# A change to a kernel

A Trainium2 kernel in raw Bass. Each change is traced through the code before it is run; then its result is given, and at the end why.

## The inputs

From the reference program:

~~~python
kernel_name = 'mk_perceiver_d1_seqx_r4_9ce5fa'
~~~

The reference program's inputs, by name, type and shape:

~~~text
x: float32 [2, 256, 256]
ctx_1024: float32 [2, 4096, 256]
L0_xattn_Wq: float32 [256, 1024]
L0_xattn_bq: float32 [1024]
L0_xattn_Wk: float32 [256, 1024]
L0_xattn_bk: float32 [1024]
L0_xattn_Wv: float32 [256, 1024]
L0_xattn_bv: float32 [1024]
L0_xattn_Wo: float32 [1024, 256]
L0_xattn_bo: float32 [256]
L0_attn_W_q: float32 [256, 256]
L0_attn_W_k: float32 [256, 256]
L0_attn_W_v: float32 [256, 256]
L0_attn_W_o: float32 [256, 256]
L0_attn_W_down_kv: float32 [256, 64]
L0_attn_W_up_k: float32 [64, 256]
L0_attn_W_up_v: float32 [64, 256]
L0_ffn_w_gate: float32 [704, 256]
L0_ffn_w_up: float32 [704, 256]
L0_ffn_w_down: float32 [256, 704]
~~~

## The kernel

This version passes the check below. Parts that the changes do not touch are left out, as marked.

~~~python
from contextlib import ExitStack
import concourse.bass as bass
from concourse import mybir
ALU = mybir.AluOpType
ACT = mybir.ActivationFunctionType
AX = mybir.AxisListType
F32 = mybir.dt.float32
F32R = mybir.dt.float32r
P = 128
def cross_attention(nc, x, ctx, Wq, bq, Wk, bk, Wv, bv, Wo, ident, y):
    B, S, D = x.shape
    CTX = ctx.shape[1]
    KT = D // P
    HD = 64
    H = Wq.shape[1] // HD
    QT = S // P
    CH = 1024
    NCH = CTX // CH
    PIECE = 512
    NP = CTX // PIECE
    PAIRS = H // 2
    STEPS = 2 * NCH
# ... lines 23 to 28 stand in the diff
    EPS = 1e-5
    assert STEPS == NP and TB * QT == 8
    with ExitStack() as st:
        def ps(name, shape):
            return st.enter_context(nc.psum_tensor(name, shape, F32))
        def tile(name, shape, dt=F32):
            return st.enter_context(nc.sbuf_tensor(name, shape, dt))
        def sem(name):
            return st.enter_context(nc.semaphore(name))
        psS = ps("psS", [P, QT, CH])
        psT = ps("psT", [P, 2, 512])
        psO = ps("psO", [P, 512])
# ... lines 41 to 67 stand in the diff
        negM = tile("negM", [P, 2 * QT])
        dif = tile("dif", [P, 2, QT, NCH])
        edif = tile("edif", [P, 2, QT, NCH])
        le = tile("le", [P, 2, QT, NCH])
        L = tile("L", [P, 2 * QT])
        rL = tile("rL", [P, 2 * QT])
        wts = tile("wts", [P, 2, QT, NCH])
        oweighed = tile("oweighed", [P, NCH, 2 * HD])
# ... lines 76 to 101 stand in the diff
            sem(n) for n in ("negM_ok", "dif_ok", "edif_ok", "le_ok", "L_ok", "rL_ok", "wts_ok"))
        post_ps, comb = sem("post_ps"), sem("comb")
        o2_ps, o2_ok, y_ps, y_ok = sem("o2_ps"), sem("o2_ok"), sem("y_ps"), sem("y_ok")
        def wait(eng, s, val):
            if isinstance(val, int) and val <= 0:
                return
            eng.wait_ge(s, val)
# ... lines 109 to 117 left out
        def piece_of(g, c, b, s):
            if s < NP - LEAD:
                return g, c, b, s + LEAD, True
            if isinstance(g, int) and c == PAIRS - 1:
                return g + 1, 0, b + 1, s + LEAD - NP, b + 1 < B
            return g + 1, c + 1, b, s + LEAD - NP, True
        def is_first(g):
# ... lines 125 to 134 stand in the diff
        def _(sp):
            sp.dma_start(y[:, :, :], x.rearrange("b (t p) d -> p (b t) d", p=P)).then_inc(s_x, 16)
            for n in range(3):
                sp.dma_start(staging[n], ctx_t[0, n]).then_inc(ctx_in[n], 16)
            def load_w(g, c):
                for k, (w, s, used) in enumerate(((Wk, raw_k, wk_ok), (Wv, raw_v, wv_ok), (Wq, raw_q, wq_ok))):
                    wait(sp, used, g * (4 if w is Wq else 2))
# ... lines 142 to 149 stand in the diff
            for half in range(2):
                sp.dma_start(bqT[half * HD:(half + 1) * HD, :], bq.rearrange("(h d) -> d h", d=HD), allow_slow_non_contiguous=True)\
                    .then_inc(s_bias, 16)
            for n in range(3, NP):
                sp.wait_ge(prep_ps, KT * (n - 2))
                sp.dma_start(staging[n % 3], ctx_t[0, n]).then_inc(ctx_in[n % 3], 16)
            def body(g, c, b):
# ... lines 157 to 159 left out
                if preps(g, b):
                    for n in range(NP):
                        sp.wait_ge(prep_ps, 2 * ((b + 1) * NP + n))
                        sp.dma_start(cst[:, :, :], ctx_t[b + 1, n]).then_inc(ctx_in[0], 16)
                wait(sp, y_ps, g)
                sp.dma_start(wo[:, :], Wo[bass.ds(c * P, P), :]).then_inc(wo_in, 16)
            pairs(sp, body)
# ... lines 167 to 173 stand in the diff
            def split_w(g, k, w_s, raw, done):
                wait(pool, raw, 16 * (g + 1))
                src = wraw[:, k, :, :]
                pool.tensor_copy(w_s[:, 0, :, :], src).then_inc(done, 1)
                wait(pool, done, 2 * g + 1)
                pool.tensor_tensor(w_s[:, 1, :, :], src, w_s[:, 0, :, :].bitcast(F32), ALU.subtract)\
                    .then_inc(done, 1)
                wait(pool, done, 2 * g + 2)
            def split_wq(g):
# ... lines 183 to 187 left out
                for twin in range(2):
                    pool.tensor_tensor(wq_s[:, 1, :, :, twin, :], src, wq_s[:, 0, :, :, 0, :].bitcast(F32),
                                       ALU.subtract).then_inc(wq_ok, 1)
                wait(pool, wq_ok, 4 * g + 4)
            def split_piece(m, slot):
                wait(pool, kraw_ok, m + 1)
                raw = kraw[:, slot % 2, :]
                pool.tensor_copy(khi[:, :], raw[:, :]).then_inc(khi_ok, 1)
                wait(pool, khi_ok, m + 1)
# ... lines 197 to 205 stand in the diff
            split_w(0, 1, wv_s, raw_v, wv_ok)
            split_wq(0)
            for m in range(LEAD):
                split_piece(m, m)
            def body(g, c, b):
                for s in range(STEPS):
                    n = g * STEPS + s
                    pg, _, _, slot, some = piece_of(g, c, b, s)
                    if s == NP - LEAD - 1 and not is_last(g):
                        wait(pool, vt_ps, n + LEAD + 1)
                        split_w(g + 1, 1, wv_s, raw_v, wv_ok)
                        wait(pool, k_ps, n + LEAD + 1)
                        split_w(g + 1, 0, wk_s, raw_k, wk_ok)
                    if s == NP - LEAD + 1 and not is_last(g):
                        wait(pool, q_ps, g + 1)
# ... lines 221 to 225 left out
        def _(pe):
            mm = pe.matmul
            def scores(n, s, qt, g):
                c, h = s // 2, s % 2
                if qt == 0:
                    if h == 0:
                        wait(pe, k_split, 4 * (n + 2))
                    if s == 0:
                        wait(pe, q_ok, 2 * (g + 1))
                wait(pe, exp_ok, 2 * (n - 1) + qt + 1)
# ... lines 236 to 243 stand in the diff
                    wait(pe, exp_ok, 2 * n + 2)
                wait(pe, pl_ok, 4 * n + t - 1)
# ... lines 246 to 252 stand in the diff
                wait(pe, pl_ok, 4 * n + t + 1)
                if t == 0:
                    wait(pe, oc_ok, n)
                if h == 0:
# ... lines 257 to 263 stand in the diff
                last.then_inc(av_ok, 1)
            def project(w_s, w_ok, pg, slot, done):
                if slot == 0:
                    wait(pe, w_ok, 2 * pg + 2)
                for i, (a, x_) in enumerate(((0, ctxT_hi), (1, ctxT_hi), (0, ctxT_lo))):
                    for kt in range(KT):
                        last = mm(psW[:, :], w_s[:, a, kt, :], x_[:, kt, slot * PIECE:(slot + 1) * PIECE],
                                  start=(i == 0 and kt == 0), stop=(i == 2 and kt == KT - 1))
                last.then_inc(done, 1)
            def turn_v():
                for k in range(KPP):
                    last = pe.transpose(psW[:, k * P:(k + 1) * P], vraw[:, k * P:(k + 1) * P], ident[:, :])
                last.then_inc(v_ps, 1)
            def project_q(g, b):
                wait(pe, wq_ok, 4 * g + 4)
                for h in range(2):
                    for i, (a, x_) in enumerate(((0, xnT_hi), (1, xnT_hi), (0, xnT_lo))):
                        for kt in range(KT):
                            last = mm(psW[:, h * S:(h + 1) * S],
                                      wq_s[:, a, kt, h, :, :].rearrange("p a d -> p (a d)"),
                                      x_[:, kt, b * S:(b + 1) * S],
                                      start=(i == 0 and kt == 0), stop=(i == 2 and kt == KT - 1))
                last.then_inc(q_ps, 1)
            def turn_ctx(arrived, count, src, kt, dst):
                wait(pe, arrived, count)
                for k in range(KPP):
                    last = pe.transpose(dst[:, k * P:(k + 1) * P], src[:, k, kt * P:(kt + 1) * P], ident[:, :])
# ... lines 291 to 297 stand in the diff
                    last = pe.transpose(psW[:, qt * P:(qt + 1) * P], on[:, qt, :], ident[:, :])
                last.then_inc(o2_ps, 1)
            def project_o(g):
                wait(pe, wo_in, 16 * (g + 1))
                for qt in range(QT):
                    last = mm(psW[:, qt * D:(qt + 1) * D], o2T[:, qt * P:(qt + 1) * P], wo[:, :],
                              start=True, stop=True)
                last.then_inc(y_ps, 1)
            pe.wait_ge(ident_ok, 1)
            for kt in range(KT):
                pe.wait_ge(xn_ok, B * QT)
# ... lines 309 to 311 left out
            for n in range(NP):
                for kt in range(KT):
                    i = KT * n + kt
                    if i == 2:
                        pe.wait_ge(xnT_l, KT)
                    wait(pe, prep_l, i - len(prep_banks) + 1)
                    turn_ctx(ctx_in[n % 3], 16 * (n // 3 + 1), staging[n % 3], kt, prep_banks[i % len(prep_banks)])
            pe.wait_ge(xnT_l, KT)
# ... lines 320 to 326 stand in the diff
                project(wk_s, wk_ok, 0, m, k_ps)
                pe.wait_ge(kraw_ok, m + 1)
                turn_v()
            pe.wait_ge(prep_l, 2 * NP)
            for qt in range(QT):
                scores(0, 0, qt, 0)
            def body(g, c, b):
                for s in range(STEPS):
                    n = g * STEPS + s
                    pg, _, _, slot, some = piece_of(g, c, b, s)
                    last_step = is_last(g) and s == STEPS - 1
                    if not last_step:
                        for qt in range(QT):
                            scores(n + 1, (s + 1) % STEPS, qt, g + 1 if s == STEPS - 1 else g)
                    turn(n, 0)
# ... lines 342 to 356 stand in the diff
                        project(wv_s, wv_ok, pg, slot, vt_ps)
                    turn(n, 2)
                    values(n, s, 0)
# ... lines 360 to 408 stand in the diff
                            turn_ctx(ctx_in[0], 16 * (3 + s + 1), cst, kt, psW)
            pairs(pe, body)
            wait(pe, oc_ok, N)
            wait(pe, y_ok, GP - 1)
            wait(pe, v_lo, N)
            for k, (h, qt) in enumerate(((0, 0), (0, 1), (1, 0), (1, 1))):
                wait(pe, comb, 8 * (GP - 1) + 2 * k - 1 if k else 0)
                post(GP - 1, h, qt)
            pe.wait_ge(comb, 8 * GP)
            turn_o(GP - 1)
            pe.wait_ge(o2_ok, GP)
            project_o(GP - 1)
        @block.scalar
        def _(act):
            def split_hi(dst, src, done):
                act.activation(dst, src, ACT.Copy).then_inc(done, 1)
            def exp(n, s, qt, g):
# ... lines 426 to 455 stand in the diff
            def p_hi(n, t):
                wait(act, t_ok, 4 * n + t + 1)
                wait(act, av_ok, 4 * n + t - TB + 1)
# ... lines 459 to 476 stand in the diff
                v_hi_(m, m)
            for qt in range(QT):
                exp(0, 0, qt, 0)
            def body(g, c, b):
                for s in range(STEPS):
                    n = g * STEPS + s
                    pg, _, _, slot, some = piece_of(g, c, b, s)
# ... lines 484 to 513 stand in the diff
                            prep_hi((b + 1) * NP + s, kt, s, psW[:, :])
            pairs(act, body)
            o2(GP - 1)
        @block.vector
        def _(dve):
            def maximum(n, s, qt, g):
                c, h = s // 2, s % 2
                wait(dve, s_ok, 2 * n + qt + 1)
                dve.tensor_reduce(negm[:, h, qt, c:c + 1], psS[:, qt, :], AX.X, ALU.max, negate=True)\
                   .then_inc(max_ok, 1)
            def p_lo(n, t):
                wait(dve, ph_ok, 4 * n + t + 1)
                dve.tensor_tensor(pT_lo[:, t, :], psT[:, t % 2, :], pT_hi[:, t, :].bitcast(F32), ALU.subtract)\
# ... lines 527 to 541 stand in the diff
                dve.tensor_tensor(ctxT_lo[:, kt, keys], src, ctxT_hi[:, kt, keys].bitcast(F32), ALU.subtract)\
                   .then_inc(prep_l, 1)
            def weigh(g):
                v4 = lambda a: a[:, :, :, :].rearrange("p h q c -> p (h q) c")
                wide = lambda a: a[:, :].unsqueeze(2).to_broadcast([P, 2 * QT, NCH])
                wait(dve, max_ok, 2 * STEPS * (g + 1))
                dve.tensor_reduce(negM[:, :], v4(negm), AX.X, ALU.min).then_inc(negM_ok, 1)
                wait(dve, negM_ok, g + 1)
                dve.tensor_tensor(v4(dif), wide(negM), v4(negm), ALU.subtract).then_inc(dif_ok, 1)
            def weigh_end(g):
# ... lines 552 to 554 left out
                wait(dve, exp_ok, 2 * STEPS * (g + 1))
                dve.tensor_tensor(v4(le), v4(edif), v4(lsum), ALU.mult).then_inc(le_ok, 1)
                wait(dve, le_ok, g + 1)
                dve.tensor_reduce(L[:, :], v4(le), AX.X, ALU.add).then_inc(L_ok, 1)
                wait(dve, L_ok, g + 1)
# ... lines 560 to 577 stand in the diff
            def add_y(g, b):
                wait(dve, y_ps, g + 1)
# ... lines 580 to 590 stand in the diff
                dve.bn_stats(bnst[:, :], y[:, r, :]).then_inc(ln_step, 1)
                wait(dve, ln_step, 2 * r + 1)
                dve.bn_aggr(mv[:, r, :], bnst[:, :]).then_inc(ln_step, 1)
            dve.wait_ge(sd_ok, 1)
            dve.reciprocal(sd[:, :], sd[:, :]).then_inc(sd_ok, 1)
            dve.wait_ge(sd_ok, 2)
            for r in range(B * QT):
                dve.tensor_scalar(xn[:, r, :], y[:, r, :], mv[:, r, 0:1], sd[:, r:r + 1], ALU.subtract, ALU.mult)\
                   .then_inc(xn_ok, 1)
            for kt in range(KT):
# ... lines 601 to 611 stand in the diff
            split_q(0)
            for m in range(LEAD):
                v_lo_(m, m)
            for qt in range(QT):
                maximum(0, 0, qt, 0)
            def body(g, c, b):
                for s in range(STEPS):
                    n = g * STEPS + s
                    _, _, _, slot, some = piece_of(g, c, b, s)
                    more = not (is_last(g) and s == STEPS - 1)
                    if s == STEPS - 1:
                        weigh(g)
                    if more:
                        if s == STEPS - 1:
                            wait(dve, dif_ok, g + 1)
                        maximum(n + 1, (s + 1) % STEPS, 0, g)
                    if s == STEPS - 1:
                        weigh_end(g)
                    p_lo(n, 0)
                    p_lo(n, 1)
# ... lines 632 to 658 stand in the diff
    D = W_q.shape[0]
    KT = D // P
    R = y.shape[1]
    QT = 2
    B = R // QT
    S = QT * P
    H = 16
    HD = D // H
# ... lines 667 to 669 left out
    EPS = 1e-5
    U = B * H
# ... lines 672 to 683 left out
    with ExitStack() as st:
        def ps(name, shape):
            return st.enter_context(nc.psum_tensor(name, shape, F32))
        def tile(name, shape, dt=F32):
            return st.enter_context(nc.sbuf_tensor(name, shape, dt))
        def sem(name):
            return st.enter_context(nc.semaphore(name))
        psP = ps("saP", [P, 2, 512])
        psS = ps("saS", [P, 2, QT, S])
        psT = ps("saT", [P, 2, KT, S])
        psO = ps("saO", [P, B, QT, D])
# ... lines 695 to 698 left out
        xn = tile("sa_xn", [P, R, D])
# ... lines 700 to 702 left out
        kT = tile("sa_kT", [P, KT, R * P])
# ... lines 704 to 711 left out
        negm = tile("sa_negm", [P, U, QT])
# ... lines 713 to 717 left out
        oT = tile("sa_oT", [P, KT, R * P])
        bnst = tile("sa_bn", [P, 6])
        mv = tile("sa_mv", [P, R, 2])
        sd = tile("sa_sd", [P, R])
        epst = tile("sa_eps", [P, 1])
# ... lines 723 to 745 left out
        wg_in, wu_in, wd_in, zero_ok = sem("ff_wg"), sem("ff_wu"), sem("ff_wd"), sem("ff_zero")
        wq, wt_ps, wt_ok = sem("ff_wq"), sem("ff_wt_ps"), sem("ff_wt_ok")
        fstat_ok, fsd_ok, fxn_ok = sem("ff_stat"), sem("ff_sdok"), sem("ff_xnok")
        chain, xq_ok, hq_ok = sem("ff_chain"), sem("ff_xq"), sem("ff_hq")
        xt_ps, xt_ok = sem("ff_xt_ps"), sem("ff_xt_ok")
        gu_ps, eg_ok, gu_free = sem("ff_gu"), sem("ff_eg"), sem("ff_gufree")
        hT_ps, hT_ok, d_ps, res_ok, stored = (sem(n) for n in ("ff_hTps", "ff_hTok", "ff_dps", "ff_res", "ff_out"))
        w_in = [sem(f"sa_w{i}") for i in range(7)]
        bo_in = sem("sa_bo_in")
        const, masks = sem("sa_const"), sem("sa_masks")
        x1_ok, stat_ok, sd_ok, xn_ok = sem("sa_x1"), sem("sa_stat"), sem("sa_sdok"), sem("sa_xnok")
        decay_a, decay_ok = sem("sa_decay_a"), sem("sa_decay_ok")
        proj_ps, proj_ok = sem("sa_proj_ps"), sem("sa_proj_ok")
        qm_ok = sem("sa_qm_ok")
        s_ok, sd_done, max_ok, exp_ok = sem("sa_s_ok"), sem("sa_sd"), sem("sa_max"), sem("sa_exp")
        t_ok, pT_ok, av_ok = sem("sa_t"), sem("sa_pTok"), sem("sa_av")
        rl_ok, on_ok, out_ps, out_ok = sem("sa_rlok"), sem("sa_on"), sem("sa_out_ps"), sem("sa_out")
        plan = [("x", 0), ("x", 1), ("kv", 0), ("kv", 1), ("q", 0), ("q", 1), ("lat", 0),
                ("k", 0), ("k", 1), ("v", 0), ("v", 1)]
        at = {key: n for n, key in enumerate(plan)}
# ... lines 766 to 778 left out
        def _(sp):
            sp.dma_start(bot[:, :], bo.rearrange("(o n) -> o n", o=1).to_broadcast([P, D])).then_inc(bo_in, 16)
# ... lines 781 to 800 left out
        def _(pool):
            pool.memset(win[:, :, FT - 1, :], 0.0).then_inc(zero_ok, 1)
            pool.memset(epst[:, :], EPS).then_inc(const, 1)
# ... lines 804 to 807 left out
            pool.affine_select(out=hm[:, :], in_=hm[:, :], compare_op=ALU.is_ge, fill=0.0, base=0,
                               pattern=[[-HD, HPT]], channel_multiplier=1).then_inc(masks, 1)
            pool.wait_ge(masks, 1)
            pool.affine_select(out=hm[:, :], in_=hm[:, :], compare_op=ALU.is_ge, fill=0.0, base=HD - 1,
                               pattern=[[HD, HPT]], channel_multiplier=-1).then_inc(masks, 1)
        @block.tensor
        def _(pe):
            mm = pe.matmul
# ... lines 816 to 845 left out
            pe.wait_ge(proj_ok, at[("x", 1)] + 1)
# ... lines 847 to 854 left out
            pe.wait_ge(proj_ok, at[("kv", 1)] + 1)
# ... lines 856 to 858 left out
            pe.wait_ge(proj_ok, at[("lat", 0)] + 1)
# ... lines 860 to 863 left out
            def scores(u):
                b, h = u // H, u % H
                if u == 0:
                    pe.wait_ge(proj_ok, at[("k", 1)] + 1)
# ... lines 868 to 875 left out
                last.then_inc(s_ok, 1)
            def turn(u):
# ... lines 878 to 884 left out
                last.then_inc(t_ok, 1)
            def values(u):
                b, h = u // H, u % H
                if u == 0:
                    pe.wait_ge(proj_ok, len(plan))
                pe.wait_ge(pT_ok, u + 1)
                for qt in range(QT):
                    for kt in range(KT):
                        last = mm(psO[:, b, qt, h * HD:(h + 1) * HD], pT[:, u % 2, kt, qt * P:(qt + 1) * P],
                                  vr[:, b * KT + kt, h * HD:(h + 1) * HD], start=(kt == 0), stop=(kt == KT - 1))
                last.then_inc(av_ok, 1)
# ... lines 896 to 986 left out
        def _(act):
            act.wait_ge(stat_ok, 2 * R)
            act.wait_ge(const, 1)
            act.activation(sd[:, :], mv[:, :, 1], ACT.Sqrt, bias=epst[:, 0:1]).then_inc(sd_ok, 1)
# ... lines 991 to 993 left out
            act.activation(rel[:, :, :], relf[:, :, :], ACT.Exp, scale=-DECAY).then_inc(decay_a, 1)
            def copy_out(key, dst, width=512, rows=P):
                n = at[key]
                act.wait_ge(proj_ps, n + 1)
                act.activation(dst, psP[0:rows, n % 2, 0:width], ACT.Copy).then_inc(proj_ok, 1)
# ... lines 999 to 1009 left out
            def weight_out(n):
# ... lines 1011 to 1018 left out
                elif n % 2 == 0:
                    act.activation(wdT[:, 0:FH, (c - 4) * P:(c - 3) * P],
                                   src[:, 0:FH * P].rearrange("p (j d) -> p j d", j=FH), ACT.Copy).then_inc(wt_ok, 1)
                else:
                    act.activation(wdT[:, FH:FT - 1, (c - 4) * P:(c - 3) * P],
                                   src[:, 0:(FH - 1) * P].rearrange("p (j d) -> p j d", j=FH - 1), ACT.Copy)
                    act.activation(wdT[0:LASTF, FT - 1, (c - 4) * P:(c - 3) * P],
                                   src[0:LASTF, (FH - 1) * P:FH * P], ACT.Copy).then_inc(wt_ok, 1)
            for u in range(U + 2):
                if turns_at(u) is not None:
                    weight_out(turns_at(u))
                if u < U:
                    b, h = u // H, u % H
                    act.wait_ge(max_ok, u + 1)
                    if u >= 2:
                        act.wait_ge(t_ok, u - 1)
                    for qt in range(QT):
                        act.activation(pr[:, u % 2, qt, :], sd_[:, u % 2, qt, :], ACT.Exp,
                                       bias=negm[:, u, qt:qt + 1], accum_out=lsum[:, b, qt, h:h + 1])\
                           .then_inc(exp_ok, 1)
                if u >= 2:
                    n = u - 2
                    act.wait_ge(t_ok, n + 1)
                    if n >= 2:
                        act.wait_ge(av_ok, n - 1)
                    act.activation(pT[:, n % 2, :, :], psT[:, n % 2, :, :], ACT.Copy).then_inc(pT_ok, 1)
            for kt in range(KT):
                act.wait_ge(out_ps, kt + 1)
                act.activation(oT[:, kt, :], psP[:, kt, :], ACT.Copy).then_inc(out_ok, 1)
            for half in range(2):
                act.wait_ge(fstat_ok, 4 * half + 4)
                act.activation(sd[:, 2 * half:2 * half + 2], mv[:, 2 * half:2 * half + 2, 1], ACT.Sqrt,
                               bias=epst[:, 0:1]).then_inc(fsd_ok, 1)
            act.wait_ge(fsd_ok, 2)
            act.activation(spare[:, :], epst[:, :], ACT.Silu)
            for half in range(2):
                act.wait_ge(xt_ps, half + 1)
                act.activation(xqT[:, :, 2 * half * P:(2 * half + 2) * P],
                               psX[:, half, :].rearrange("p (k c) -> p k c", k=KT), ACT.Copy).then_inc(xt_ok, 1)
            for r in range(R + 1):
# ... lines 1059 to 1063 left out
                if r >= 1:
                    n = r - 1
                    for half in range(2):
# ... lines 1067 to 1069 left out
                        if half == 0:
                            act.activation(hT[:, n % 2, 0:FH, :].rearrange("p a b -> p (a b)"), psX[:, 0, 0:FH * P],
                                           ACT.Copy).then_inc(hT_ok, 1)
                        else:
                            act.activation(hT[:, n % 2, FH:FT - 1, :].rearrange("p a b -> p (a b)"),
                                           psX[:, 1, 0:(FH - 1) * P], ACT.Copy)
                            act.activation(hT[0:LASTF, n % 2, FT - 1, :], psX[0:LASTF, 1, (FH - 1) * P:FH * P],
                                           ACT.Copy).then_inc(hT_ok, 1)
        @block.vector
        def _(dve):
            dve.wait_ge(bo_in, 16)
            for r in range(R):
                dve.tensor_tensor(y[:, r, :], y[:, r, :], bot[:, :], ALU.add).then_inc(x1_ok, 1)
            for r in range(R):
# ... lines 1084 to 1088 left out
                dve.bn_aggr(mv[:, r, :], bnst[:, :]).then_inc(stat_ok, 1)
            dve.wait_ge(sd_ok, 1)
            dve.reciprocal(sd[:, :], sd[:, :]).then_inc(sd_ok, 1)
            dve.wait_ge(sd_ok, 2)
# ... lines 1093 to 1096 left out
            dve.tensor_scalar(decay[:, :, :], rel[:, :, :], float(D) ** -0.5, None, ALU.mult).then_inc(decay_ok, 1)
            dve.wait_ge(masks, 2)
            for h in range(H):
                dve.wait_ge(proj_ok, at[("q", h // HPT)] + 1)
# ... lines 1101 to 1163 left out
            for half in range(2):
                dve.wait_ge(out_ps, KT + half + 1)
                rows = y[:, 2 * half:2 * half + 2, :]
# ... lines 1167 to 1219 left out
def perceiver_layer(nc, x, ctx, xWq, xbq, xWk, xbk, xWv, xbv, xWo, xbo, W_q, W_k, W_v, W_o, W_down_kv, W_up_k,
                    W_up_v, w_gate, w_up, w_down, out):
    B, S, D = x.shape
    with nc.sbuf_tensor("ident", [P, P], F32) as ident, nc.sbuf_tensor("y", [P, B * S // P, D], F32) as y:
# ... lines 1224 to 1245 left out
~~~

## The check

Each version is built for the chip and then run in the instruction-level simulator with its race detector on. The run must end, and the outputs must be finite and agree with the reference within bounds. A version can fail by a data race, a semaphore race, a deadlock, NaN or inf, wrong values, a read of memory that it has not written, or a refusal by the build. The simulator fills memory that was never written with NaN and refuses most reads of bytes that still belong to an earlier tile. The race detector takes semaphore waits and drains, with what follows from them, as order. Queue order serves between TensorE's matmuls and transposes, except in the row-tile case below; on another engine it does not order a compute instruction's write after an earlier compute instruction's read, whatever the distance. It also counts as data races, when nothing orders them, two engines on one PSUM bank and 32-partition quadrant, reads included; two matmuls from different row tiles of one tiling mode into one bank and quadrant; and two Pool instructions in which different Q7 cores both read or both write the same 16 partitions, the cores being counted from each operand's start partition. A wait on an engine's compute instruction covers its earlier compute instructions. Most reads of SBUF or PSUM bytes last written under another tensor's name are refused, padding included.

## Change 1, to the kernel above

~~~diff
--- before.py
+++ after.py
@@ -23,6 +23,9 @@
     GP = B * PAIRS
     N = GP * STEPS
     LEAD = 4
+    KRING = 3
+    VRING = 6
+    ORING = 5
     KPP = PIECE // P
     TB = CH // (2 * P)
     SCALE = float(HD) ** -0.5
@@ -41,27 +44,26 @@
         psW = ps("psW", [P, 512])
         ctxT_hi = tile("ctxT_hi", [P, KT, CTX], F32R)
         ctxT_lo = tile("ctxT_lo", [P, KT, CTX], F32R)
-        kT = tile("kT", [P, NCH, 2, 2, PIECE], F32R)
+        kT = tile("kT", [P, KRING, 2, 2, PIECE], F32R)
         khi = tile("khi", [P, PIECE], F32R)
-        v = tile("v", [P, NP, KPP, 2, 2, HD], F32R)
+        v = tile("v", [P, VRING, KPP, 2, 2, HD], F32R)
         kraw = tile("kraw", [P, 2, PIECE])
         vraw = tile("vraw", [P, PIECE])
-        prob = tile("prob", [P, QT, CH])
+        prob = tile("prob", [P, 2, QT, CH])
         pT_hi = tile("pT_hi", [P, TB, 512], F32R)
         pT_lo = tile("pT_lo", [P, TB, 512], F32R)
-        oT = tile("oT", [P, 2, NCH, S])
+        oT = tile("oT", [P, 2, ORING, S])
         wraw = tile("wraw", [P, 3, KT, P])
         wo = tile("wo", [P, D])
         wk_s = tile("wk_s", [P, 2, KT, P], F32R)
         wv_s = tile("wv_s", [P, 2, KT, P], F32R)
         wq_s = tile("wq_s", [P, 2, KT, 2, 2, HD], F32R)
-        qraw = tile("qraw", [P, 2, S])
-        q_hi = tile("q_hi", [P, 2, S], F32R)
-        q_lo = tile("q_lo", [P, 2, S], F32R)
+        q_hi = tile("q_hi", [P, 2, 2, S], F32R)
+        q_lo = tile("q_lo", [P, 2, 2, S], F32R)
         xnT_hi = tile("xnT_hi", [P, KT, B * S], F32R)
         xnT_lo = tile("xnT_lo", [P, KT, B * S], F32R)
         cst = tile("cst", [P, KPP, D])
-        staging = [cst[:, :, :], oT[:, 0, :, :], oT[:, 1, :, :]]
+        staging = [cst[:, :, :], oT[:, 0, 0:KPP, :], oT[:, 1, 0:KPP, :]]
         prep_banks = [psT[:, 0, :], psT[:, 1, :]] + [psS[:, a, b:b + 512] for a in range(QT) for b in (0, 512)]
         negm = tile("negm", [P, 2, QT, NCH])
         lsum = tile("lsum", [P, 2, QT, NCH])
@@ -76,26 +78,25 @@
         on = tile("on", [P, QT, 2 * HD])
         o2T = tile("o2T", [P, S])
         biases = tile("biases", [P, PAIRS, 4])
-        bias = tile("bias", [P, 4])
         bqT = tile("bqT", [P, H])
         bnst = tile("bnst", [P, 6])
         mv = tile("mv", [P, B * QT, 2])
         sd = tile("sd", [P, B * QT])
         epst = tile("epst", [P, 1])
-        xn = prob[:, :, :].rearrange("p a (b d) -> p (a b) d", d=D)[:, 0:B * QT, :]
+        xn = prob[:, 0, :, :].rearrange("p a (b d) -> p (a b) d", d=D)[:, 0:B * QT, :]
         s_x, s_bias, s_bo = sem("s_x"), sem("s_bias"), sem("s_bo")
         ctx_in = [sem(f"ctx_in{i}") for i in range(3)]
         khi_ok = sem("khi_ok")
         raw_k, raw_v, raw_q, wo_in = sem("raw_k"), sem("raw_v"), sem("raw_q"), sem("wo_in")
         ident_ok, const_ok = sem("ident_ok"), sem("const_ok")
         ln_step, sd_ok, xn_ok, xnT_ps, xnT_h, xnT_l = (sem(f"ln{i}") for i in range(6))
-        bq8_ok, bias_ok = sem("bq8_ok"), sem("bias_ok")
+        bq8_ok = sem("bq8_ok")
         prep_ps, prep_h, prep_l = sem("prep_ps"), sem("prep_h"), sem("prep_l")
         k_ps, v_ps, kraw_ok, k_split = sem("k_ps"), sem("v_ps"), sem("kraw_ok"), sem("k_split")
         vt_ps, vraw_ok = sem("vt_ps"), sem("vraw_ok")
         v_hi, v_lo = sem("v_hi"), sem("v_lo")
         wk_ok, wv_ok, wq_ok = sem("wk_ok"), sem("wv_ok"), sem("wq_ok")
-        q_ps, qraw_ok, q_ok = sem("q_ps"), sem("qraw_ok"), sem("q_ok")
+        q_ps, qh_ok, q_ok = sem("q_ps"), sem("qh_ok"), sem("q_ok")
         s_ok, max_ok, exp_ok = sem("s_ok"), sem("max_ok"), sem("exp_ok")
         t_ok, ph_ok, pl_ok, av_ok, oc_ok = (sem(n) for n in ("t_ok", "ph_ok", "pl_ok", "av_ok", "oc_ok"))
         negM_ok, dif_ok, edif_ok, le_ok, L_ok, rL_ok, wts_ok = (
@@ -125,10 +126,14 @@
             return isinstance(g, int) and g == 0
         def is_last(g):
             return isinstance(g, int) and g == GP - 1
+        def key_slot(m):
+            return (m // 2) % KRING
+        def out_slot(g, c):
+            return (NCH * g + c) % ORING
         def preps(g, b):
             return isinstance(g, int) and g % PAIRS == PAIRS - 1 and b + 1 < B
         def prep_at_x1(g, b, s):
-            return preps(g, b) and s not in (0, 1, STEPS - 2)
+            return preps(g, b) and s not in (0, 1, 2, 3, STEPS - 2)
         ctx_t = ctx.rearrange("b (n t p) d -> b n p t d", t=KPP, p=P)
         block = st.enter_context(nc.Block())
         @block.sync
@@ -142,8 +147,7 @@
                     sp.dma_start(wraw[:, k, :, :], w.rearrange("(t p) n -> p t n", p=P)[:, :, bass.ds(c * P, P)])\
                         .then_inc(s, 16)
             load_w(0, 0)
-            bias_loads = ((biases[:, :, 0], bk), (biases[:, 1:PAIRS, 1], bv[0:(PAIRS - 1) * P]),
-                          (biases[:, 0:1, 1], bv[(PAIRS - 1) * P:PAIRS * P]))
+            bias_loads = ((biases[:, :, 0], bk), (biases[:, :, 1], bv))
             for dst, src in bias_loads:
                 sp.dma_start(dst, src.rearrange("(a p) -> p a", p=P), allow_slow_non_contiguous=True)\
                     .then_inc(s_bias, 16)
@@ -167,7 +171,7 @@
         @block.gpsimd
         def _(pool):
             pool.memset(ident[:, :], 0.0).then_inc(const_ok, 1)
-            pool.memset(epst[:, :], EPS).then_inc(const_ok, 1)
+            pool.memset(epst[:, :], EPS / SCALE ** 2).then_inc(const_ok, 1)
             pool.wait_ge(const_ok, 2)
             pool.affine_select(out=ident[:, :], in_=ident[:, :], compare_op=ALU.not_equal, fill=1.0, base=0,
                                pattern=[[-1, P]], channel_multiplier=1).then_inc(ident_ok, 1)
@@ -197,9 +201,9 @@
                 half = slice(HD * (slot % 2), HD * (slot % 2) + HD)
                 for h in range(2):
                     own = slice(HD * h, HD * h + HD)
-                    pool.tensor_copy(kT[half, slot // 2, h, 0, :], raw[own, :])\
+                    pool.tensor_copy(kT[half, key_slot(m), h, 0, :], raw[own, :])\
                         .then_inc(k_split, 1)
-                    pool.tensor_tensor(kT[half, slot // 2, h, 1, :], raw[own, :], khi[own, :].bitcast(F32),
+                    pool.tensor_tensor(kT[half, key_slot(m), h, 1, :], raw[own, :], khi[own, :].bitcast(F32),
                                        ALU.subtract).then_inc(k_split, 1)
                 wait(pool, k_split, 4 * m + 4)
             split_w(0, 0, wk_s, raw_k, wk_ok)
@@ -236,8 +240,9 @@
                 for i, (q, part) in enumerate(((q_hi, 0), (q_lo, 0), (q_hi, 1))):
                     for half in range(2):
                         rows = slice(HD * half, HD * half + HD)
-                        last = mm(psS[:, qt, half * PIECE:(half + 1) * PIECE], q[rows, h, qt * P:(qt + 1) * P],
-                                  kT[rows, c, h, part, :], start=(i == 0), stop=(i == 2))
+                        last = mm(psS[:, qt, half * PIECE:(half + 1) * PIECE],
+                                  q[rows, g % 2, h, qt * P:(qt + 1) * P],
+                                  kT[rows, key_slot(STEPS * g + 2 * c), h, part, :], start=(i == 0), stop=(i == 2))
                 last.then_inc(s_ok, 1)
             def turn(n, t):
                 if t == 0:
@@ -246,7 +251,7 @@
                 for k in range(2):
                     for qt in range(QT):
                         last = pe.transpose(psT[:, t % 2, k * S + qt * P:k * S + qt * P + P],
-                                            prob[:, qt, (2 * t + k) * P:(2 * t + k + 1) * P], ident[:, :])
+                                            prob[:, n % 2, qt, (2 * t + k) * P:(2 * t + k + 1) * P], ident[:, :])
                 last.then_inc(t_ok, 1)
             def values(n, s, t):
                 c, h = s // 2, s % 2
@@ -257,7 +262,7 @@
                     wait(pe, v_lo, n + t // 2 + 1)
                 for k in range(2):
                     kt = 2 * t + k
-                    w = v[:, 2 * c + kt // KPP, kt % KPP, h, :, :].rearrange("p a d -> p (a d)")
+                    w = v[:, (n - n % 2 + kt // KPP) % VRING, kt % KPP, h, :, :].rearrange("p a d -> p (a d)")
                     mm(psO[:, 0:S], w, pT_hi[:, t, k * S:(k + 1) * S], start=(kt == 0), stop=False)
                     last = mm(psO[:, 0:S], w, pT_lo[:, t, k * S:(k + 1) * S], start=False,
                               stop=(kt == 2 * TB - 1))
@@ -291,7 +296,8 @@
                 last.then_inc(prep_ps, 1)
             def post(g, h, qt):
                 for c in range(NCH):
-                    last = pe.transpose(psW[:, c * P:(c + 1) * P], oT[:, h, c, qt * P:(qt + 1) * P], ident[:, :])
+                    last = pe.transpose(psW[:, c * P:(c + 1) * P], oT[:, h, out_slot(g, c), qt * P:(qt + 1) * P],
+                                        ident[:, :])
                 last.then_inc(post_ps, 1)
             def turn_o(g):
                 for qt in range(QT):
@@ -320,7 +326,7 @@
             project_q(0, 0)
             for m in range(LEAD):
                 wait(pe, prep_l, 2 * m + 2)
-                wait(pe, qraw_ok, 2)
+                wait(pe, q_ok, 2)
                 wait(pe, v_lo, m)
                 project(wv_s, wv_ok, 0, m, vt_ps)
                 pe.wait_ge(vraw_ok, m + 1)
@@ -342,15 +348,11 @@
                     turn(n, 1)
                     if preps(g, b) and s > 0:
                         wait(pe, prep_l, 2 * ((b + 1) * NP + s))
-                    elif b > 0 and isinstance(g, int) and c == 0 and s == 0:
+                    elif b > 0 and c == 0 and s == 0:
                         wait(pe, prep_l, 2 * (b + 1) * NP)
-                    elif s == 1 and not is_first(g):
-                        wait(pe, comb, 8 * (g - 1) + 3)
-                    elif s == 2 and not is_first(g):
-                        wait(pe, comb, 8 * (g - 1) + 7)
-                    elif s == 3 and not is_first(g):
+                    elif s == 5 and not is_first(g):
                         wait(pe, o2_ok, g)
-                    elif s == 4 and not is_first(g):
+                    elif s == 6 and not is_first(g):
                         wait(pe, y_ok, g)
                     if some:
                         wait(pe, v_lo, n + LEAD)
@@ -360,49 +362,42 @@
                     if some:
                         wait(pe, vraw_ok, n + LEAD + 1)
                         project(wk_s, wk_ok, pg, slot, k_ps)
-                    if s in (0, 1) and not is_first(g):
-                        wait(pe, oc_ok, (g - 1) * STEPS + 7 + s)
-                        wait(pe, kraw_ok, n + LEAD + 1)
-                        post(g - 1, s, 0)
-                    if s == STEPS - 2 and not is_last(g):
-                        wait(pe, kraw_ok, n + LEAD + 1)
-                        project_q(g + 1, b + 1 if preps(g, b) else b)
-                    if prep_at_x1(g, b, s):
-                        wait(pe, kraw_ok, n + LEAD + 1)
-                        turn_ctx(ctx_in[0], 16 * (3 + s + 1), cst, 0, psW)
                     turn(n, 3)
                     values(n, s, 1)
                     if some:
-                        if s in (0, 1) and not is_first(g):
-                            wait(pe, comb, 8 * (g - 1) + 4 * s + 1)
+                        wait(pe, kraw_ok, n + LEAD + 1)
+                    if s < 4 and not is_first(g):
+                        wait(pe, oc_ok, (g - 1) * STEPS + 7 + s // 2)
+                        post(g - 1, s // QT, s % QT)
+                    elif s == STEPS - 2 and not is_last(g):
+                        project_q(g + 1, b + 1 if preps(g, b) else b)
+                    elif prep_at_x1(g, b, s):
+                        turn_ctx(ctx_in[0], 16 * (3 + s + 1), cst, 0, psW)
+                    values(n, s, 2)
+                    if some:
+                        if s < 4 and not is_first(g):
+                            wait(pe, comb, 8 * (g - 1) + 2 * s + 1)
                         elif s == STEPS - 2:
-                            wait(pe, qraw_ok, 2 * (g + 2))
+                            wait(pe, q_ok, 2 * (g + 2))
                         elif prep_at_x1(g, b, s):
                             wait(pe, prep_l, 2 * ((b + 1) * NP + s) + 1)
+                        turn_v()
+                    values(n, s, 3)
+                    if s in (4, 5) and not is_first(g):
+                        wait(pe, v_lo, min(n + LEAD + 1, N))
+                        if s == 4:
+                            wait(pe, comb, 8 * g)
+                            turn_o(g - 1)
                         else:
-                            wait(pe, kraw_ok, n + LEAD + 1)
-                        turn_v()
-                    values(n, s, 2)
-                    values(n, s, 3)
-                    if s < 4 and not is_first(g):
-                        wait(pe, v_lo, n + LEAD + 1)
-                    if s in (0, 1) and not is_first(g):
-                        post(g - 1, s, 1)
-                    elif s == 2 and not is_first(g):
-                        wait(pe, comb, 8 * g)
-                        turn_o(g - 1)
-                    elif s == 3 and not is_first(g):
-                        wait(pe, o2_ok, g)
-                        project_o(g - 1)
+                            wait(pe, o2_ok, g)
+                            project_o(g - 1)
                     if preps(g, b):
                         for kt in range(1 if prep_at_x1(g, b, s) else 0, KT):
                             if kt and not prep_at_x1(g, b, s):
                                 wait(pe, prep_l, 2 * ((b + 1) * NP + s) + 1)
-                            elif s in (0, 1):
-                                wait(pe, comb, 8 * (g - 1) + 4 * s + 3)
-                            elif s == 2:
+                            elif s == 4:
                                 wait(pe, o2_ok, g)
-                            elif s == 3:
+                            elif s == 5:
                                 wait(pe, y_ok, g)
                             else:
                                 wait(pe, v_lo, n + LEAD + 1)
@@ -426,30 +421,28 @@
                 c, h = s // 2, s % 2
                 wait(act, max_ok, 2 * n + qt + 1)
                 if qt == 0:
-                    wait(act, t_ok, 4 * n)
+                    wait(act, t_ok, 4 * (n - 1))
                 if s == 0 and qt == 0:
                     wait(act, le_ok, g)
-                act.activation(prob[:, qt, :], psS[:, qt, :], ACT.Exp, bias=negm[:, h, qt, c:c + 1],
+                act.activation(prob[:, n % 2, qt, :], psS[:, qt, :], ACT.Exp, bias=negm[:, h, qt, c:c + 1],
                                accum_out=lsum[:, h, qt, c:c + 1]).then_inc(exp_ok, 1)
             def raw_k_(m, pg, slot):
-                if slot == 0:
-                    wait(act, bias_ok, pg + 1)
                 wait(act, k_ps, m + 1)
                 wait(act, k_split, 4 * (m - 1))
-                act.activation(kraw[:, slot % 2, :], psW[:, :], ACT.Identity, bias=bias[:, 0:1])\
+                act.activation(kraw[:, slot % 2, :], psW[:, :], ACT.Identity,
+                               bias=biases[:, pg % PAIRS, 0:1])\
                    .then_inc(kraw_ok, 1)
             def v_raw(m):
                 wait(act, vt_ps, m + 1)
                 act.activation(vraw[:, :], psW[:, :], ACT.Copy).then_inc(vraw_ok, 1)
             def v_hi_(m, slot):
                 wait(act, v_ps, m + 1)
-                split_hi(v[:, slot, :, :, 0, :], psW[:, :].rearrange("p (k h d) -> p k h d", k=KPP, h=2), v_hi)
-            def q_raw(g):
-                wait(act, bias_ok, g + 1)
+                split_hi(v[:, m % VRING, :, :, 0, :], psW[:, :].rearrange("p (k h d) -> p k h d", k=KPP, h=2), v_hi)
+            def q_high(g):
                 wait(act, q_ps, g + 1)
                 for h in range(2):
-                    act.activation(qraw[:, h, :], psW[:, h * S:(h + 1) * S], ACT.Identity, scale=SCALE,
-                                   bias=bias[:, 2 + h:3 + h]).then_inc(qraw_ok, 1)
+                    act.activation(q_hi[:, g % 2, h, :], psW[:, h * S:(h + 1) * S], ACT.Identity,
+                                   bias=biases[:, g % PAIRS, 2 + h:3 + h]).then_inc(qh_ok, 1)
             def prep_hi(count, kt, piece, src):
                 wait(act, prep_ps, 2 * count + kt + 1)
                 split_hi(ctxT_hi[:, kt, piece * PIECE:(piece + 1) * PIECE], src, prep_h)
@@ -459,18 +452,19 @@
                 split_hi(pT_hi[:, t, :], psT[:, t % 2, :], ph_ok)
             def o2(g):
                 wait(act, o2_ps, g + 1)
-                act.activation(o2T[:, :], psW[:, 0:S], ACT.Identity, bias=bias[:, 1:2])\
+                act.activation(o2T[:, :], psW[:, 0:S], ACT.Identity, bias=biases[:, g % PAIRS, 1:2])\
                    .then_inc(o2_ok, 1)
             act.wait_ge(ln_step, 2 * B * QT)
             act.wait_ge(const_ok, 2)
-            act.activation(sd[:, :], mv[:, :, 1], ACT.Sqrt, bias=epst[:, 0:1]).then_inc(sd_ok, 1)
+            act.activation(sd[:, :], mv[:, :, 1], ACT.Sqrt, scale=SCALE ** -2, bias=epst[:, 0:1]).then_inc(sd_ok, 1)
             for kt in range(KT):
                 act.wait_ge(xnT_ps, kt + 1)
                 split_hi(xnT_hi[:, kt, :], psS[:, kt, 0:B * S], xnT_h)
             for n in range(NP):
                 for kt in range(KT):
                     prep_hi(n, kt, n, prep_banks[(KT * n + kt) % len(prep_banks)])
-            q_raw(0)
+            act.wait_ge(bq8_ok, 1)
+            q_high(0)
             for m in range(LEAD):
                 v_raw(m)
                 raw_k_(m, 0, m)
@@ -484,30 +478,31 @@
                     if s == STEPS - 1:
                         wait(act, dif_ok, g + 1)
                         act.activation(edif[:, :, :, :], dif[:, :, :, :], ACT.Exp).then_inc(edif_ok, 1)
+                    more = not (is_last(g) and s == STEPS - 1)
+                    after = (n + 1, (s + 1) % STEPS)
                     p_hi(n, 0)
                     p_hi(n, 1)
                     if some:
                         v_raw(n + LEAD)
                     p_hi(n, 2)
+                    if more:
+                        exp(*after, 0, g + 1 if s == STEPS - 1 else g)
                     if some:
                         raw_k_(n + LEAD, pg, slot)
+                    p_hi(n, 3)
                     if s == STEPS - 2 and not is_last(g):
-                        q_raw(g + 1)
+                        q_high(g + 1)
                     if prep_at_x1(g, b, s):
                         prep_hi((b + 1) * NP + s, 0, s, psW[:, :])
-                    p_hi(n, 3)
+                    if more:
+                        exp(*after, 1, g + 1 if s == STEPS - 1 else g)
                     if some:
                         v_hi_(n + LEAD, slot)
-                    if not (is_last(g) and s == STEPS - 1):
-                        for qt in range(QT):
-                            exp(n + 1, (s + 1) % STEPS, qt, g + 1 if s == STEPS - 1 else g)
                     wait(act, av_ok, 4 * n + 4)
-                    if s == 0:
-                        wait(act, post_ps, 4 * g - 2)
-                    if s == 1:
-                        wait(act, post_ps, 4 * g)
-                    act.activation(oT[:, s % 2, s // 2, :], psO[:, 0:S], ACT.Copy).then_inc(oc_ok, 1)
-                    if s == 2 and not is_first(g):
+                    if s in (2, 3):
+                        wait(act, post_ps, 4 * (g - 1) + 2 * (s - 1))
+                    act.activation(oT[:, s % 2, out_slot(g, s // 2), :], psO[:, 0:S], ACT.Copy).then_inc(oc_ok, 1)
+                    if s == 4 and not is_first(g):
                         o2(g - 1)
                     if preps(g, b):
                         for kt in range(1 if prep_at_x1(g, b, s) else 0, KT):
@@ -527,15 +522,15 @@
                    .then_inc(pl_ok, 1)
             def v_lo_(m, slot):
                 wait(dve, v_hi, m + 1)
-                dve.tensor_tensor(v[:, slot, :, :, 1, :], psW[:, :].rearrange("p (k h d) -> p k h d", k=KPP, h=2),
-                                  v[:, slot, :, :, 0, :].bitcast(F32), ALU.subtract).then_inc(v_lo, 1)
+                at = m % VRING
+                dve.tensor_tensor(v[:, at, :, :, 1, :], psW[:, :].rearrange("p (k h d) -> p k h d", k=KPP, h=2),
+                                  v[:, at, :, :, 0, :].bitcast(F32), ALU.subtract).then_inc(v_lo, 1)
             def split_q(g):
-                wait(dve, qraw_ok, 2 * g + 2)
-                wait(dve, s_ok, 2 * STEPS * g)
-                dve.tensor_copy(q_hi[:, :, :], qraw[:, :, :]).then_inc(q_ok, 1)
-                wait(dve, q_ok, 2 * g + 1)
-                dve.tensor_tensor(q_lo[:, :, :], qraw[:, :, :], q_hi[:, :, :].bitcast(F32), ALU.subtract)\
-                   .then_inc(q_ok, 1)
+                for h in range(2):
+                    wait(dve, qh_ok, 2 * g + 2)
+                    dve.scalar_tensor_tensor(q_lo[:, g % 2, h, :], psW[:, h * S:(h + 1) * S],
+                                             biases[:, g % PAIRS, 2 + h:3 + h], q_hi[:, g % 2, h, :].bitcast(F32),
+                                             ALU.add, ALU.subtract).then_inc(q_ok, 1)
             def prep_lo(count, kt, piece, src):
                 wait(dve, prep_h, 2 * count + kt + 1)
                 keys = slice(piece * PIECE, (piece + 1) * PIECE)
@@ -560,18 +555,20 @@
                 dve.reciprocal(rL[:, :], L[:, :]).then_inc(rL_ok, 1)
                 wait(dve, rL_ok, g + 1)
                 dve.tensor_tensor(v4(wts), v4(edif), wide(rL), ALU.mult).then_inc(wts_ok, 1)
-            def combine(g, k):
+            def weigh_out(g, k):
                 h, qt = k // QT, k % QT
-                base = 8 * g + 2 * k
                 wait(dve, post_ps, 4 * g + k + 1)
                 if k == 0:
                     wait(dve, wts_ok, g + 1)
-                    wait(dve, o2_ps, g)
-                wait(dve, comb, base)
+                wait(dve, comb, 8 * g + 2 * k)
                 dve.tensor_tensor(oweighed[:, :, :], psW[:, :].rearrange("p (c d) -> p c d", c=NCH),
                                   wts[:, h, qt, :].unsqueeze(2).to_broadcast([P, NCH, 2 * HD]), ALU.mult)\
                    .then_inc(comb, 1)
-                wait(dve, comb, base + 1)
+            def add_out(g, k):
+                h, qt = k // QT, k % QT
+                if k == 0:
+                    wait(dve, o2_ps, g)
+                wait(dve, comb, 8 * g + 2 * k + 1)
                 dve.tensor_reduce(on[:, qt, h * HD:(h + 1) * HD],
                                   oweighed[:, :, :].rearrange("p c (a d) -> p d (c a)", a=2), AX.X, ALU.add)\
                    .then_inc(comb, 1)
@@ -580,11 +577,6 @@
                 wait(dve, y_ok, g)
                 rows = y[:, b * QT:(b + 1) * QT, :].rearrange("p q d -> p (q d)")
                 dve.tensor_tensor(rows, psW[:, :], rows, ALU.add).then_inc(y_ok, 1)
-            def take_bias(g, c):
-                wait(dve, kraw_ok, STEPS * g)
-                wait(dve, o2_ok, g - 1)
-                dve.tensor_scalar(bias[:, :].unsqueeze(1), biases[:, bass.ds(c, 1), :], 1.0, None, ALU.mult)\
-                   .then_inc(bias_ok, 1)
             dve.wait_ge(s_x, 16)
             for r in range(B * QT):
                 wait(dve, ln_step, 2 * r)
@@ -601,11 +593,10 @@
                 dve.wait_ge(xnT_h, kt + 1)
                 dve.tensor_tensor(xnT_lo[:, kt, :], psS[:, kt, 0:B * S], xnT_hi[:, kt, :].bitcast(F32),
                                   ALU.subtract).then_inc(xnT_l, 1)
-            dve.wait_ge(s_bias, 16 * 5)
+            dve.wait_ge(s_bias, 16 * 4)
             dve.tensor_scalar(biases[:, :, 2:4], bqT[:, :].rearrange("p (a h) -> p a h", h=2), SCALE, None,
                               ALU.mult).then_inc(bq8_ok, 1)
             dve.wait_ge(bq8_ok, 1)
-            take_bias(0, 0)
             for n in range(NP):
                 for kt in range(KT):
                     prep_lo(n, kt, n, prep_banks[(KT * n + kt) % len(prep_banks)])
@@ -632,27 +623,26 @@
                     if more:
                         maximum(n + 1, (s + 1) % STEPS, 1, g)
                     p_lo(n, 2)
-                    if s in (0, 1) and not is_first(g):
-                        combine(g - 1, 2 * s)
+                    if s < 4 and not is_first(g):
+                        weigh_out(g - 1, s)
+                    p_lo(n, 3)
+                    if s < 4 and not is_first(g):
+                        add_out(g - 1, s)
                     if s == STEPS - 2 and not is_last(g):
                         split_q(g + 1)
                     if prep_at_x1(g, b, s):
                         prep_lo((b + 1) * NP + s, 0, s, psW[:, :])
-                    p_lo(n, 3)
                     if some:
                         v_lo_(n + LEAD, slot)
-                    if s in (0, 1) and not is_first(g):
-                        combine(g - 1, 2 * s + 1)
-                    if s == 3 and not is_first(g):
-                        add_y(g - 1, b - 1 if isinstance(g, int) and c == 0 else b)
-                    if s == NP - LEAD - 1:
-                        take_bias(g + 1, piece_of(g, c, b, NP - 1)[1])
+                    if s == 5 and not is_first(g):
+                        add_y(g - 1, b - 1 if c == 0 else b)
                     if preps(g, b):
                         for kt in range(1 if prep_at_x1(g, b, s) else 0, KT):
                             prep_lo((b + 1) * NP + s, kt, s, psW[:, :])
             pairs(dve, body)
             for k in range(2 * QT):
-                combine(GP - 1, k)
+                weigh_out(GP - 1, k)
+                add_out(GP - 1, k)
             add_y(GP - 1, B - 1)
 def self_attention_and_ffn(nc, W_q, W_k, W_v, W_o, W_down_kv, W_up_k, W_up_v, bo, w_gate, w_up, w_down, ident, y,
                            out):
~~~

### Trace

1. The hunks in order.
 - Constants: `KRING = 3`, `VRING = 6`, `ORING = 5`.
 - Tiles: kT goes 4 to 3 slots, v 8 to 6, prob 1 to 2, oT 4 to 5. `q_hi`/`q_lo` double by `g % 2`; `qraw` and `bias` go. `staging` and `xn` become slices.
 - Semaphores: `bias_ok` goes, `qraw_ok` becomes `qh_ok`.
 - Helpers: `key_slot`, `out_slot`, a narrower `prep_at_x1`.
 - Bias DMAs: three become two. The `epst` value is divided by SCALE².
 - Pool: kT indices.
 - PE: indices in scores, turn, values and post; psW order within a step.
 - ACT: `exp` moves between the p_hi calls; `q_high`, bias reads, Sqrt scale, oT waits.
 - DVE: `split_q` reads psW; `combine` splits into `weigh_out`/`add_out`; `take_bias` goes; `add_y` moves to s == 5.

2. Sizes. `D = 256`, `KT = QT = 2`, `NCH = 4`, and `NP = STEPS = 8` fit the psW slices and the assert. Per partition, kT falls 8192 B, v falls 8192, prob grows 8192, oT grows 2048, qraw frees 2048, and the q pair grows 4096. The net is about 4 KiB less, so space closes. `oT[:, 0, 0:KPP, :]` is [P, 4, 256], as a staging piece needs. `xn` is drawn from 8 rows for `B * QT = 4`.

3. kT ring. Pool at step n writes piece m = n+4 into `(m // 2) % 3`. At n = 8, m = 12 goes to slot 0, which held pair 3 (pieces 6, 7), read by scores 6 and 7. At n = 9, m = 13 takes the other half of that slot. Can scores(7) still be reading? Pool waits `kraw_ok, m + 1`; that needs k_ps from a project issued after scores(9), and the Trainium skill's TensorE page says matmuls complete in program order. The reader uses `key_slot(STEPS * g + 2 * c)`; the call across the pair edge passes g+1 with s = 0, giving pair 4(g+1), the pair written. This closes.

4. v ring. `v_hi_(n + LEAD)` writes (n+4) % 6, the slot of piece n-2. For n even, steps n-2 and n-1 read it; for n odd, steps n-3 and n-2. v_hi waits `v_ps` from `turn_v` in step n, after all those values. The reader's `(n - n % 2 + kt // KPP) % VRING` at n = 9, kt = 4 is piece 9, slot 3, matching `m % VRING`. `v_lo` is waited to n+1 and then n+2 on h = 0. This closes.

5. prob. exp(n+1) writes half (n+1) % 2, last read by turn(n-1). `wait(act, t_ok, 4 * (n - 1))` with the argument n+1 is 4n, exactly turn(n-1, 3). Turn waits `exp_ok, 2 * n + 2`. xn lies in half 0, and exp(0) follows the xn transposes through the xnT, q and scores chain.

6. oT ring. The slot is (4g+c) % 5. At g = 1, c = 0 takes slot 4, while posts of pair 0 read slots 0 to 3. c = 1 takes slot 0, still wanted by post. The copy at s = 2 (h = 0) waits post_ps 4(g-1)+2, the two h = 0 posts; at s = 3 it waits 4(g-1)+4. For g = 2, c = 0 takes slot 3, which pair 0 used; its posts were covered by the wait at s = 3 of g = 1. Post itself waits `oc_ok` (g-1)*8+7 for h = 0 and +8 for h = 1. This closes.

7. psW in a step with s < 4. Project v (after v_lo n+4), ACT v_raw, project k (after vraw_ok), raw_k, then `wait(pe, kraw_ok, n + LEAD + 1)`, post. DVE weigh_out counts comb 8(g-1)+2s+1; PE waits for that before turn_v; v_hi and v_lo follow. No two engines meet on the bank. The tail has comb +1, +3 and +5 before posts 1, 2 and 3, each the preceding weigh_out.

8. psW at s = 4..7. turn_o waits v_lo `min(n + LEAD + 1, N)` and comb 8g. v_lo really totals N, so the min serves the last pair. Project v at s = 5 waits `o2_ok, g`, and at s = 6 `y_ok, g`. In a preps pair, prep_l 2((b+1)*8+s) covers the last prep of the step before. That prep waited o2_ok at s = 4 and y_ok at s = 5 ahead of turn_ctx kt = 1, since both steps have prep_at_x1. Steps 0 to 3 and 6 send kt = 0 through `v_lo, n + LEAD + 1`. The next batch's s = 0 waits prep_l 2(b+1)*8.

9. Does the new ACT/DVE order deadlock? Take a step with post. exp(n+1, 0) needs max(n+1, 0), at the top of the DVE body, from scores at the top of the PE body; those need exps of n, issued in the previous ACT trip. raw_k needs project k, behind values 0 and p_lo 0. Post needs kraw and values 1. DVE weigh_out needs post, after p_lo 2. PE values 2 needs p_lo 2, already issued; values 3 needs p_lo 3, which follows weigh_out. At s = 7, edif needs dif_ok from weigh, le needs edif and exp_ok 16(g+1), both earlier, and exp of the next pair needs le_ok g+1. At s = 6, project_q precedes q_high, split_q, q_ok 2(g+2) and turn_v in order. No cycle appears.

10. q path. ACT writes psW + bias; DVE forms (psW + bias) - q_hi, with one PSUM tensor input, legal by the skill's PSUM page. Both ops wait `qh_ok, 2 * g + 2`, so ACT has left the bank. q_hi[g % 2] is overwritten after q_ps g+1, which follows all scores of g-2. Two q_ok increments per pair match 2(g+1). Scaling: sqrt(64 var + 64 eps) inverted is SCALE times rstd, and bq is still multiplied by SCALE, so q keeps its value. y holds unscaled x, so the residual is unchanged.

11. Biases. Two loads plus two bqT halves give 16*4. DVE waits for it, and ACT waits `bq8_ok` before its first bias read. Column 1 is unshifted now, and `o2(g)` reads `g % PAIRS`, the right pair.

12. DVE reuse. oweighed is rewritten after comb 8g+2k (add_out k-1). wts is rewritten at s = 7 after add_out waited on weigh_out 3. `on` is rewritten after o2_ps g. rL is rewritten after wts_ok was waited. wo is reloaded after y_ps g, later now but needed only in the next pair at s = 5.

13. Is g a plain integer? `pairs` stands in lines left out. Ring indices and `min(n + LEAD + 1, N)` need an integer, while the older `isinstance(g, int)` tests hint at a register loop once. The diff drops several of those tests, which fits static unrolling, but nothing printed settles it.

14. Forecast: no fault is found in the printed lines. The riskiest new access is the oT copy into slot (4g+1) % 5, closed by `wait(act, post_ps, 4 * (g - 1) + 2 * (s - 1))`. The remaining doubt is the unseen loop form. A pass is expected.

Verdict before the run: it passes the check (chance of passing: 85 in 100).

### Result

The version passed the check. It also gave the right result on a Trainium2 chip.

## Why change 1 passed

A near version failed with a data race:

~~~text
PsumBankConflict: PSUM bank conflict (core 0): DVE READ(psW) and the earlier Activation READ(psW) both use PSUM bank 7, partitions 0-31, and nothing orders them: the earlier instruction is Activation instruction #21 and engine DVE is only synchronized with Activation instructions through #20.
Prior Instruction I-12558 : ACT Activation out=[dt.float32r@q_hi_set+256:[[1024, 128], [1, 256]]] in=[dt.float32@psW_set+256:[[512, 128], [1, 256]], dt.float32@biases_set+3:[[32, 128], [1, 1]], 1, 0] func=ActivationFunctionType.Identity  update:S[qh_ok]++1
[cut]
~~~

From that version to this one:

~~~diff
--- before.py
+++ after.py
@@ -385,5 +385,5 @@
                     values(n, s, 3)
                     if s in (4, 5) and not is_first(g):
-                        wait(pe, v_lo, n + LEAD + 1)
+                        wait(pe, v_lo, min(n + LEAD + 1, N))
                         if s == 4:
                             wait(pe, comb, 8 * g)
@@ -528,5 +528,5 @@
             def split_q(g):
                 for h in range(2):
-                    wait(dve, qh_ok, 2 * g + h + 1)
+                    wait(dve, qh_ok, 2 * g + 2)
                     dve.scalar_tensor_tensor(q_lo[:, g % 2, h, :], psW[:, h * S:(h + 1) * S],
                                              biases[:, g % PAIRS, 2 + h:3 + h], q_hi[:, g % 2, h, :].bitcast(F32),
~~~

The place that could break most easily is `split_q`. ACT's `q_high` reads psW twice, once per head. The new DVE `scalar_tensor_tensor` also reads psW, because `qraw` is gone.

The heads use different columns but one bank on the same partitions. The Trainium skill's PSUM page says two engines, reads included, collide per bank and quadrant. DVE must therefore wait for both ACT reads, not only its own head's. `wait(dve, qh_ok, 2 * g + 2)` does that, since each pair gives two `qh_ok` increments.

The near version waited `2 * g + h + 1`. At g = 0, h = 0 that is 1, which covers only ACT's first read. The message names that case: ACT #21 writes `q_hi_set+256` with bias `biases_set+3`, so head 1 of pair 0, and DVE is synchronized only through #20. Counting ACT instructions gives one Sqrt, two xnT splits, sixteen context splits, then head 0 as #20 and head 1 as #21. Both reads use bank 7.

The rings hold as well. `wait(act, post_ps, 4 * (g - 1) + 2 * (s - 1))` keeps an oT slot until its posts have read it. `wait(act, t_ok, 4 * (n - 1))` protects the prob half about to be rewritten.

The trace in hindsight. Step 10 decided it: it noted that both DVE ops wait `qh_ok, 2 * g + 2`, "so ACT has left the bank", which is exactly what the near version lacked. Steps 3 to 6 closed the rings, and their slot and semaphore counts recompute correctly. Step 2's net of about 4 KiB less also recomputes.

Step 13 is loose: "The diff drops several of those tests"; it drops two, one in the PE wait and one in the `add_y` call. That step also guessed at `pairs`, which is left out. The pass settles the doubt in effect: the version builds and runs with these ring indices and with `min(n + LEAD + 1, N)`. Step 14 ranked the oT copy riskiest; its wait does close it.

To carry over. When a change lets a second engine read a PSUM bank directly instead of an SBUF copy, check that it waits for the other engine's last access to that bank and quadrant, even where the columns differ and both only read.
